# A change to a kernel

A Trainium2 kernel in Tile for eight cores. Each change is traced through the code before it is run; then its result is given, and at the end why.

## The inputs

From the reference program:

~~~python
kernel_name = 'mk_decoder_postln_d1_seqx_r4_d88e9d'
~~~

The reference program's inputs, by name, type and shape, before any split over the cores:

~~~text
x: bfloat16 [4, 512, 256]
ctx_1024: bfloat16 [4, 64, 256]
L0_attn_wq: bfloat16 [256, 256]
L0_attn_wk: bfloat16 [256, 256]
L0_attn_wv: bfloat16 [256, 256]
L0_attn_wo: bfloat16 [256, 256]
L0_xattn_wq: bfloat16 [256, 256]
L0_xattn_bq: bfloat16 [256]
L0_xattn_wk: bfloat16 [256, 256]
L0_xattn_bk: bfloat16 [256]
L0_xattn_wv: bfloat16 [256, 256]
L0_xattn_bv: bfloat16 [256]
L0_xattn_wo: bfloat16 [256, 256]
L0_xattn_bo: bfloat16 [256]
L0_ffn_router_w: bfloat16 [256, 8]
L0_ffn_router_b: bfloat16 [8]
L0_ffn_w1: bfloat16 [8, 256, 256]
L0_ffn_b1: bfloat16 [8, 256]
L0_ffn_w2: bfloat16 [8, 256, 256]
L0_ffn_b2: bfloat16 [8, 256]
~~~

## The kernel

This version passes the check below.

~~~python
import ml_dtypes
import numpy as np
import concourse.bass as bass
import concourse.tile as tile
from concourse import mybir
F32 = mybir.dt.float32
BF16 = mybir.dt.bfloat16
ALU = mybir.AluOpType
AF = mybir.ActivationFunctionType
AX = mybir.AxisListType
PSUM = bass.MemoryType.PSUM
NEG = -30000.0
PICKED = -1.0e30
def input_shard_spec():
    return {
        "x": (("core_a", "core_b"), None, None),
        "ctx_1024": (("core_a", "core_b"), None, None),
        "L0_attn_wq": ("hbm", None),
        "L0_attn_wk": ("hbm", None),
        "L0_attn_wv": ("hbm", None),
    }
C_ID, C_CT, C_M1, C_M2, C_TRI, C_IOTA, C_RA, C_MB, C_MC, C_SB, C_SC, C_TROW = (
    0, 128, 256, 384, 512, 640, 768, 774, 779, 797, 809, 817)
C_I64 = 817 + 512
C_N = C_I64 + 128
def _constants():
    k = np.arange(128)[:, None]
    q = np.arange(128)[None, :]
    cb = np.zeros((128, C_N), np.float32)
    cb[:, C_ID:C_ID + 128] = k == q
    cb[:, C_CT:C_CT + 128] = np.where(k > q, NEG, 0.0)
    lt = (k < q).astype(np.float32)
    cb[:, C_M1:C_M1 + 128] = np.where(k == q, -1024.0, 1.0 - lt)
    cb[:, C_M2:C_M2 + 128] = np.where(k == q, -2048.0, 2 * lt)
    cb[:, C_TRI:C_TRI + 128] = lt
    cb[:, C_IOTA:C_IOTA + 128] = q + 1
    cb[:, C_RA:C_RA + 6] = [1, -1, 0, 2, 1, 0]
    for j in range(4):
        r = 32 * j + 16
        cb[r, C_MB] = 4
        cb[r + 1, C_MB] = 512
        cb[r + 2, C_MB + 1 + j] = 4
        for g in range(2):
            cb[r, C_MC + 9 * g] = 4
            cb[r + 1, C_MC + 9 * g] = 512
            cb[r + 2, C_MC + 9 * g + 1 + 4 * g + j] = 4
    cb[:12, C_SB:C_SB + 12] = lt[:12, :12]
    cb[:8, C_SC:C_SC + 8] = lt[:8, :8]
    cb[:, C_TROW:C_TROW + 512] = np.repeat(np.arange(4), 128)
    cb[:, C_I64:C_I64 + 128] = np.where(k == q, 64.0, 0.0)
    cf = np.zeros((128, 512 + 128 + 16), np.float32)
    cf[:, :512] = np.arange(512)
    cf[:, 512:640] = np.eye(128)
    cf[:, 640:656] = np.repeat(np.arange(4) * 128, 4)
    qp = np.zeros((128, 4, 8, 32), np.float32)
    qp[:, :, :, 16] = np.arange(128)[:, None, None]
    qp[:, :, :, 17] = np.arange(4)[None, :, None]
    qp[:, :, :, 18] = 1
    return cb.astype(ml_dtypes.bfloat16), cf, qp.astype(ml_dtypes.bfloat16).reshape(128, 1024)
def kernel(tc, ins, outs):
    nc = tc.nc
    out = outs[0]
    pid = nc.partition_id()
    half = pid % 2
    batch = pid // 2
    with (
        tc.tile_pool(name="const", bufs=1) as cpool,
        tc.tile_pool(name="wts", bufs=1) as wpool,
        tc.tile_pool(name="acts", bufs=1) as apool,
        tc.tile_pool(name="work", bufs=2) as work,
        tc.tile_pool(name="ab", bufs=2, space=PSUM) as psab,
        tc.tile_pool(name="ps", bufs=2, space=PSUM) as ps,
        tc.tile_pool(name="pst", bufs=1, space=PSUM) as pst,
        tc.tile_pool(name="pso", bufs=1, space=PSUM) as pso,
    ):
        cbn, cfn, qpn = _constants()
        cb = cpool.tile([128, C_N], BF16, name="cb")
        cf = cpool.tile([128, 656], F32, name="cf")
        q_pad = apool.tile([128, 4, 8, 32], BF16, name="q_pad")
        nc.scalar.dma_start(cb[:], nc.inline_tensor(cbn, name="const_bf")[:, :])
        nc.gpsimd.dma_start(q_pad[:].rearrange("p t h d -> p (t h d)"), nc.inline_tensor(qpn, name="const_qp")[:, :])
        nc.gpsimd.dma_start(cf[:], nc.inline_tensor(cfn, name="const_f")[:, :])
        ident = cb[:, C_ID:C_ID + 128]
        identf = cf[:, 512:640]
        ones = cpool.tile([128, 512], BF16, name="ones")
        nc.vector.memset(ones[:], 1.0)
        nhalf = cpool.tile([128, 2], F32, name="nhalf")
        nc.vector.memset(nhalf[:], -0.5)
        gm = cpool.tile([128, 8], F32, name="gm")
        nc.gpsimd.memset(gm[:], 1.0)
        nc.gpsimd.affine_select(gm[:], gm[:], pattern=[[-16, 8]], compare_op=ALU.is_ge, fill=0.0, base=0, channel_multiplier=1)
        nc.gpsimd.affine_select(gm[:], gm[:], pattern=[[16, 8]], compare_op=ALU.is_ge, fill=0.0, base=15, channel_multiplier=-1)
        oh8 = cpool.tile([8, 8, 128], BF16, name="oh8")
        nc.gpsimd.memset(oh8[:], 0.0)
        nc.gpsimd.affine_select(oh8[:], oh8[:], pattern=[[-1, 8], [0, 128]], compare_op=ALU.not_equal, fill=1.0, base=0, channel_multiplier=1)
        oh16 = cpool.tile([16, 16, 64], BF16, name="oh16")
        nc.gpsimd.memset(oh16[:], 0.0)
        nc.gpsimd.affine_select(oh16[:], oh16[:], pattern=[[-1, 16], [0, 64]], compare_op=ALU.not_equal, fill=1.0, base=0, channel_multiplier=1)
        isz = cpool.tile([128, 1], F32, name="isz")
        x_bf = apool.tile([128, 4, 256], BF16, name="x_bf")
        nc.sync.dma_start(x_bf[:], ins["x"][0].rearrange("(t p) c -> p t c", p=128))
        w3 = wpool.tile([128, 3, 256], BF16, name="w3")
        for i, n in enumerate(("wq", "wk", "wv")):
            nc.scalar.dma_start(w3[:, i, :], ins["L0_attn_" + n][:, :])
        x_own = apool.tile([128, 2, 256], BF16, name="x_own")
        nc.sync.dma_start(x_own[:], ins["x"][0, bass.ds(half * 256, 256), :].rearrange("(t p) c -> p t c", p=128))
        wo = wpool.tile([128, 2, 256], BF16, name="wo")
        nc.sync.dma_start(wo[:], ins["L0_attn_wo"][:].rearrange("(t p) c -> p t c", p=128))
        xw = {}
        for n in ("wq", "wk", "wv", "wo"):
            xw[n] = wpool.tile([128, 2, 256], BF16, name="x" + n)
            nc.sync.dma_start(xw[n][:], ins["L0_xattn_" + n].rearrange("(t p) c -> p t c", p=128))
        ctx_bf = apool.tile([64, 256], BF16, name="ctx_bf")
        nc.sync.dma_start(ctx_bf[:], ins["ctx_1024"][0])
        bq = wpool.tile([128, 2], BF16, name="bq")
        bk = wpool.tile([128, 2], BF16, name="bk")
        nc.gpsimd.dma_start(bq[:], ins["L0_xattn_bq"][:].rearrange("(t p) -> p t", p=128))
        nc.gpsimd.dma_start(bk[:], ins["L0_xattn_bk"][:].rearrange("(t p) -> p t", p=128))
        bv = wpool.tile([1, 256], BF16, name="bv")
        bo = wpool.tile([1, 256], BF16, name="bo")
        nc.gpsimd.dma_start(bv[:], ins["L0_xattn_bv"][:].unsqueeze(0))
        nc.gpsimd.dma_start(bo[:], ins["L0_xattn_bo"][:].unsqueeze(0))
        rw = wpool.tile([128, 2, 8], BF16, name="rw")
        nc.gpsimd.dma_start(rw[:], ins["L0_ffn_router_w"][:].rearrange("(t p) e -> p t e", p=128))
        rb = wpool.tile([1, 8], BF16, name="rb")
        nc.gpsimd.dma_start(rb[:], ins["L0_ffn_router_b"][:].unsqueeze(0))
        b1 = wpool.tile([128, 8, 2], BF16, name="b1")
        nc.gpsimd.dma_start(b1[:], ins["L0_ffn_b1"][:].rearrange("e (t p) -> p e t", p=128))
        b2 = wpool.tile([8, 256], BF16, name="b2")
        nc.gpsimd.dma_start(b2[:], ins["L0_ffn_b2"][:, :])
        w1 = wpool.tile([128, 8, 2, 256], BF16, name="w1")
        w2 = wpool.tile([128, 8, 2, 256], BF16, name="w2")
        def transpose_to(dst, srcs, p=128):
            pt = pst.tile([128, len(srcs), 128], BF16, name="pt", tag="pt")
            for i, s in enumerate(srcs):
                nc.tensor.transpose(pt[:, i, :p], s, ident[:p, :p])
            nc.any.tensor_copy(dst, pt[:, :, :p])
        xT = apool.tile([128, 2, 512], BF16, name="xT")
        w3T = wpool.tile([128, 2, 3, 128], BF16, name="w3T")
        ptx = psab.tile([128, 2, 4, 128], BF16, name="ptx", tag="ab")
        ptw = psab.tile([128, 2, 3, 128], BF16, name="ptw", tag="ab")
        for c in range(2):
            for t in range(4):
                nc.tensor.transpose(ptx[:, c, t, :], x_bf[:, t, c * 128:(c + 1) * 128], ident)
        nc.vector.tensor_copy(xT[:, 0, :], ptx[:, 0].rearrange("p t k -> p (t k)"))
        nc.scalar.activation(xT[:, 1, :], ptx[:, 1].rearrange("p t k -> p (t k)"), AF.Copy)
        for c in range(2):
            for i in range(3):
                nc.tensor.transpose(ptw[:, c, i, :], w3[:, i, c * 128:(c + 1) * 128], ident)
        nc.vector.tensor_copy(w3T[:, 0], ptw[:, 0])
        nc.scalar.activation(w3T[:, 1], ptw[:, 1], AF.Copy)
        k_pad = apool.tile([128, 4, 8, 32], BF16, name="k_pad")
        v_aug = apool.tile([128, 4, 8, 17], BF16, name="v_aug")
        qTm = apool.tile([128, 8, 512], BF16, name="qTm", tag="bigB")
        kT = apool.tile([128, 2, 512], BF16, name="kT")
        nc.gpsimd.memset(k_pad[:], 0.0)
        for g in range(4):
            nc.gpsimd.memset(qTm[:, 2 * g:2 * g + 2, :], 0.0)
        nc.gpsimd.memset(v_aug[:], 1.0)
        misc = pso.tile([128, 512], F32, name="misc")
        def keep_warm(n):
            for _ in range(n):
                nc.tensor.matmul(misc[:], ident, cb[:, C_TROW:C_TROW + 512], start=True, stop=True)
        y_all = apool.tile([128, 4, 24, 16], BF16, name="y_all")
        a_all = apool.tile([128, 4, 24, 16], F32, name="a_all")
        pqs = []
        for u in range(2):
            pq = psab.tile([128, 2, 512], F32, name="pq", tag="ab")
            for i in range(2):
                t = 2 * u + i
                for c in range(2):
                    nc.tensor.matmul(pq[:, i, :384], xT[:, c, t * 128:(t + 1) * 128], w3T[:, c].rearrange("p a b -> p (a b)"), start=(c == 0), stop=(c == 1))
            nc.scalar.activation(a_all[:, 2 * u:2 * u + 2].rearrange("p t a b -> p t (a b)"), pq[:, :, :384], AF.Abs)
            pqs.append(pq)
        for u in range(2):
            nc.scalar.activation(y_all[:, 2 * u:2 * u + 2].rearrange("p t a b -> p t (a b)"), pqs[u][:, :, :384], AF.Copy)
        def top2(t0, nt, lo, n, name):
            src = a_all[:, t0:t0 + nt, lo:lo + n, :]
            hi = src[:, :, :, 0:8], src[:, :, :, 8:16]
            v = nc.vector
            H = work.tile([128, nt, n, 8], F32, name="th" + name, bufs=1)
            L = work.tile([128, nt, n, 8], F32, name="tl" + name, bufs=1)
            v.tensor_tensor((H[:]), (hi[0]), (hi[1]), ALU.max)
            v.tensor_tensor((L[:]), (hi[0]), (hi[1]), ALU.min)
            w = 8
            while w > 1:
                w //= 2
                H2 = work.tile([128, nt, n, w], F32, name=f"th{name}{w}", bufs=1)
                L2 = work.tile([128, nt, n, w], F32, name=f"tl{name}{w}", bufs=1)
                M2 = work.tile([128, nt, n, w], F32, name=f"tm{name}{w}", bufs=1)
                v.tensor_tensor((M2[:]), (H[:, :, :, 0:w]), (H[:, :, :, w:2 * w]), ALU.min)
                v.tensor_tensor((L2[:]), (L[:, :, :, 0:w]), (L[:, :, :, w:2 * w]), ALU.max)
                v.tensor_tensor((H2[:]), (H[:, :, :, 0:w]), (H[:, :, :, w:2 * w]), ALU.max)
                v.tensor_tensor((L2[:]), (L2[:]), (M2[:]), ALU.max)
                H, L = H2, L2
            return H, L
        def wT(src, name):
            dst = wpool.tile([128, 2, 256], BF16, name=name)
            pt = pst.tile([128, 2, 2, 128], BF16, name="pt", tag="pt")
            for c in range(2):
                for t in range(2):
                    nc.tensor.transpose(pt[:, c, t, :], src[:, t, c * 128:(c + 1) * 128], ident)
            nc.any.tensor_copy(dst[:].rearrange("p c (t k) -> p c t k", t=2), pt[:])
            return dst
        xwT = {n: wT(xw[n], "xT" + n) for n in ("wq", "wk", "wv", "wo")}
        ctxT = apool.tile([128, 2, 64], BF16, name="ctxT")
        transpose_to(ctxT[:], [ctx_bf[:, c * 128:(c + 1) * 128] for c in range(2)], p=64)
        bqf = wpool.tile([128, 2], F32, name="bqf")
        bkf = wpool.tile([128, 2], F32, name="bkf")
        nc.vector.tensor_copy(bqf[:], bq[:])
        nc.vector.tensor_scalar(bkf[:], bk[:], 0.25, None, ALU.mult)
        kbd = apool.tile([128, 2, 8, 64], BF16, name="kbd")
        for d in range(2):
            pk = ps.tile([128, 512], F32, name="pk", tag="ps")
            for c in range(2):
                nc.tensor.matmul(pk[:, :64], xwT["wk"][:, c, d * 128:(d + 1) * 128], ctxT[:, c, :], start=(c == 0), stop=(c == 1))
            k2 = work.tile([128, 64], F32, name="k2")
            nc.scalar.activation(k2[:], pk[:, :64], AF.Identity, bias=bkf[:, d:d + 1], scale=0.25)
            nc.gpsimd.tensor_tensor(kbd[:, d], k2[:].unsqueeze(1).to_broadcast([128, 8, 64]), gm[:].unsqueeze(2).to_broadcast([128, 8, 64]), ALU.mult)
        vbd = apool.tile([128, 8, 2, 17], BF16, name="vbd")
        nc.gpsimd.memset(vbd[:], 0.0)
        nc.gpsimd.memset(vbd[0:64, :, 0, 16:17], 1.0)
        nc.gpsimd.memset(vbd[64:128, :, 1, 16:17], 1.0)
        pv = ps.tile([128, 512], F32, name="pv", tag="ps")
        for i in range(2):
            sl = slice(64 * i, 64 * i + 64)
            for c in range(2):
                nc.tensor.matmul(pv[sl, :256], ctxT[:, c, :], xwT["wv"][:, c, :], start=(c == 0), stop=False)
            nc.tensor.matmul(pv[sl, :256], ones[0:1, 0:64], bv[:], start=False, stop=True)
        for i in range(2):
            sl = slice(64 * i, 64 * i + 64)
            nc.vector.tensor_copy(vbd[sl, :, i, 0:16], pv[sl, :256].rearrange("p (a b d) -> p a b d", b=2, d=16)[:, :, i, :])
        woT = wT(wo, "woT")
        keep_warm(30)
        qs = apool.tile([128, 4, 8], F32, name="qs")
        km4 = apool.tile([128, 4, 8], F32, name="km4")
        for u in range(2):
            t0 = 2 * u
            H, L = top2(t0, 2, 0, 16, "qk")
            nc.vector.tensor_tensor(qs[:, t0:t0 + 2], H[:, :, 0:8, 0], L[:, :, 0:8, 0], ALU.add)
            nc.vector.tensor_copy(km4[:, t0:t0 + 2], H[:, :, 8:16, 0])
            keep = work.tile([128, 2, 16, 16], BF16, name="keep")
            nc.vector.tensor_tensor(keep[:], a_all[:, t0:t0 + 2, 0:16], L[:].to_broadcast([128, 2, 16, 16]), ALU.is_ge)
            nc.vector.tensor_tensor(k_pad[:, t0:t0 + 2, :, 0:16], y_all[:, t0:t0 + 2, 8:16], keep[:, :, 8:16], ALU.mult)
            nc.vector.tensor_tensor(q_pad[:, t0:t0 + 2, :, 0:16], y_all[:, t0:t0 + 2, 0:8], keep[:, :, 0:8], ALU.mult)
        for g in range(2):
            ptk = psab.tile([128, 4, 128], BF16, name="ptk", tag="ab")
            for t in range(4):
                nc.tensor.transpose(ptk[:, t, :], k_pad[:, t, 4 * g:4 * g + 4, :].rearrange("p a b -> p (a b)"), ident)
            ptq = ps.tile([128, 4, 128], BF16, name="ptq", tag="ps")
            for t in range(4):
                nc.tensor.transpose(ptq[:, t, :], q_pad[:, t, 4 * g:4 * g + 4, :].rearrange("p a b -> p (a b)"), ident)
            nc.vector.tensor_copy(kT[:, g, :].rearrange("p (t k) -> p t k", t=4), ptk[:])
            for j in range(4):
                sl = slice(32 * j, 32 * j + 32)
                dst, src = qTm[sl, 4 * g + j, :].rearrange("p (t k) -> p t k", t=4), ptq[sl]
                if j % 2 == 0:
                    nc.scalar.activation(dst, src, AF.Copy, scale=0.25)
                else:
                    nc.vector.tensor_scalar(dst, src, 0.25, None, ALU.mult)
        H, L = top2(0, 4, 16, 8, "v")
        keepv = work.tile([128, 4, 8, 16], BF16, name="keepv")
        nc.vector.tensor_tensor(keepv[:], a_all[:, :, 16:24], L[:].to_broadcast([128, 4, 8, 16]), ALU.is_ge)
        nc.vector.tensor_tensor(v_aug[:, :, :, 0:16], y_all[:, :, 16:24], keepv[:], ALU.mult)
        nc.vector.tensor_copy(w1[:, 0, 0, 0:1], kT[:, 0, 0:1])
        nc.vector.tensor_copy(w2[:, 0, 0, 0:1], kT[:, 1, 0:1])
        nc.sync.dma_start(w1[:], ins["L0_ffn_w1"][:].rearrange("e (t p) h -> p e t h", p=128))
        nc.sync.dma_start(w2[:], ins["L0_ffn_w2"][:].rearrange("e (t p) h -> p e t h", p=128))
        km = apool.tile([128, 8], F32, name="km")
        nc.vector.tensor_reduce(km[:], km4[:].rearrange("p t h -> p h t"), AX.X, ALU.max)
        pk8 = ps.tile([128, 512], F32, name="pk8", tag="ps")
        nc.tensor.transpose(pk8[:8, :128], km[:], identf)
        kmx = apool.tile([8, 1], F32, name="kmx")
        nc.vector.tensor_reduce(kmx[:], pk8[:8, :128], AX.X, ALU.max)
        kdiag = apool.tile([8, 8], F32, name="kdiag")
        nc.vector.tensor_scalar(kdiag[:], identf[:8, :8], kmx[:], None, ALU.mult)
        onef = cpool.tile([128, 128], F32, name="onef")
        nc.vector.memset(onef[:], 1.0)
        pkb = ps.tile([128, 512], F32, name="pkb", tag="ps")
        nc.tensor.matmul(pkb[:, :8], onef[0:8, :], kdiag[:], start=True, stop=True)
        bound = apool.tile([128, 4, 8], F32, name="bound")
        nc.vector.tensor_tensor(bound[:], qs[:], pkb[:, :8].unsqueeze(1).to_broadcast([128, 4, 8]), ALU.mult)
        ones128 = ones[:, 0:128]
        sA = [apool.tile([128, 1024], BF16, name=f"sA{i}") for i in range(4)]
        sE = [apool.tile([128, 512], BF16, name=f"sE{i}") for i in range(4)]
        for i in range(4):
            nc.gpsimd.memset(sA[i][:, 0:64], -1.0)
            nc.gpsimd.memset(sE[i][:, 0:64], -0.5)
            nc.gpsimd.memset(sA[i][0:64, 0:64], 1.0)
            nc.gpsimd.memset(sE[i][0:64, 0:64], 0.5)
        eps = cpool.tile([128, 2], F32, name="eps")
        nc.gpsimd.memset(eps[:, 0:1], -1e-30)
        m64 = cpool.tile([128, 1], F32, name="m64")
        nc.gpsimd.memset(m64[:], -64.0)
        i64 = cb[:, C_I64:C_I64 + 128]
        causal_t = cb[:, C_CT:C_CT + 128]
        o_own = apool.tile([128, 4, 128], BF16, name="o_own")
        cnt = [misc[:, 32 * g:32 * g + 32].rearrange("p (t h x) -> p t h x", t=4, h=4) for g in range(2)]
        pos = [misc[:, 64 + 68 * i:132 + 68 * i].rearrange("p (t d) -> p t d", t=4) for i in range(4)]
        hard = apool.tile([128, 2, 4, 4], BF16, name="hard")
        state = {}
        def stage1(pr):
            pc = ps.tile([128, 2, 256], F32, name="pc", tag="ps")
            eC = work.tile([128, 2, 256], BF16, name="eC")
            sC = work.tile([128, 2, 256], BF16, name="sC")
            eA = []
            for i in range(2):
                h = 2 * pr + i
                g, j = h // 4, h % 4
                pa = psab.tile([128, 1024], F32, name="pa", tag="ab")
                for c, dst in ((0, pa[:, 0:512]), (1, pa[:, 512:896]), (3, pa[:, 896:1024]), (2, pc[:, i, :])):
                    nc.tensor.matmul(dst, kT[:, g, c * 128:(c + 1) * 128], qTm[:, h, c * 128:512], start=(c < 2 or (c == 2 and i == 0)), stop=False, skip_group_check=True)
                    nc.tensor.matmul(dst[:, 0:128], ident, causal_t, start=False, stop=True, skip_group_check=True)
                e = work.tile([128, 1024], BF16, name="eA", bufs=4)
                b = 2 * (pr % 2) + i
                nc.scalar.activation(sA[b][:, 64:1024], pa[:, 64:1024], AF.Sign, bias=eps[:, 0:1])
                nc.vector.tensor_scalar(sE[b][:, 64:512], pa[:, 64:512], 0.0, 0.5, ALU.is_ge, ALU.subtract)
                nc.scalar.activation(e[:, 0:512], pa[:, 0:512], AF.Exp)
                nc.tensor.matmul(pa[:, 512:1024], i64, sA[b][:, 512:1024], start=False, stop=True, skip_group_check=True)
                nc.scalar.activation(e[:, 512:1024], pa[:, 512:1024], AF.Exp, bias=m64[:])
                eA.append(e)
            nc.scalar.activation(sC[:], pc[:], AF.Sign, bias=eps[:, 0:1])
            nc.tensor.matmul(pc[:].rearrange("p a b -> p (a b)"), i64, sC[:].rearrange("p a b -> p (a b)"), start=False, stop=True, skip_group_check=True)
            nc.scalar.activation(eC[:], pc[:], AF.Exp, bias=m64[:])
            state[pr] = (eA, eC, sC)
        def chunk(a, c_, i, b, c, t):
            if c == 0:
                return a[:, 128 * t:128 * t + 128]
            if c == 1:
                return a[:, 512 + 128 * (t - 1):512 + 128 * t]
            if c == 3:
                return a[:, 896:1024]
            return c_[:, i, 128 * (t - 2):128 * (t - 1)]
        def count(pr):
            eA, eC, sC = state[pr]
            for i in range(2):
                h = 2 * pr + i
                g, j = h // 4, h % 4
                b = 2 * (pr % 2) + i
                for t in range(4):
                    dst = cnt[g][:, t, j, :]
                    nc.tensor.matmul(dst, sA[b][:, 128 * t:128 * t + 128], cb[:, C_RA:C_RA + 2], start=True, stop=False)
                    nc.tensor.matmul(dst, sE[b][:, 128 * t:128 * t + 128], cb[:, C_RA + 2:C_RA + 4], start=False, stop=(t == 0))
                    for c in range(1, t + 1):
                        nc.tensor.matmul(dst, chunk(sA[b], sC, i, b, c, t), cb[:, C_RA + 4:C_RA + 6], start=False, stop=(c == t))
        def finish(pr):
            eA, eC, sC = state.pop(pr)
            for i in range(2):
                h = 2 * pr + i
                b = 2 * (pr % 2) + i
                pA = eA[i]
                rk = ps.tile([128, 512], F32, name="rk", tag="ps")
                nc.tensor.matmul(rk[:], cb[:, C_M1:C_M1 + 128], sA[b][:, 0:512], start=True, stop=False)
                nc.tensor.matmul(rk[:], cb[:, C_M2:C_M2 + 128], sE[b][:], start=False, stop=False)
                nc.tensor.matmul(rk[:, 128:512], ones128, sA[b][:, 512:896], start=False, stop=False)
                nc.tensor.matmul(rk[:, 384:512], ones128, sA[b][:, 896:1024], start=False, stop=False)
                nc.tensor.matmul(rk[:, 256:512], ones128, sC[:, i, :], start=False, stop=False)
                nc.tensor.matmul(rk[:], ones128, cb[:, C_TROW:C_TROW + 512], start=False, stop=True)
                nc.vector.scalar_tensor_tensor(pA[:, 0:512], rk[:], 0.0, eA[i][:, 0:512], ALU.is_le, ALU.mult)
                po = pos[h % 4]
                for t in range(4):
                    for c in range(t + 1):
                        nc.tensor.matmul(po[:, t, :], chunk(pA, eC, i, b, c, t), v_aug[:, c, h, :], start=(c == 0), stop=(c == t))
                rd = work.tile([128, 4], F32, name="rd")
                nc.vector.reciprocal(rd[:], po[:, :, 16])
                nc.vector.tensor_tensor(o_own[:, :, 16 * h:16 * h + 16], po[:, :, 0:16], rd[:].unsqueeze(2).to_broadcast([128, 4, 16]), ALU.mult)
        def flags(g):
            ct = work.tile([128, 4, 4], F32, name="ct")
            fl = work.tile([128, 4, 4], F32, name="fl")
            f2 = work.tile([128, 4, 4], F32, name="f2")
            bd = cf[:, 640:656].rearrange("p (t h) -> p t h", t=4)
            nc.vector.tensor_tensor(ct[:], cnt[g][:, :, :, 0], bd, ALU.add)
            nc.vector.tensor_tensor(fl[:], cnt[g][:, :, :, 1], ct[:], ALU.add)
            nc.vector.tensor_scalar(fl[:], fl[:], 0.0, None, ALU.is_lt)
            nc.vector.scalar_tensor_tensor(fl[:], ct[:], 0.0, fl[:], ALU.is_gt, ALU.max)
            nc.vector.tensor_scalar(f2[:], bound[:, :, 4 * g:4 * g + 4], 312.0, None, ALU.is_gt)
            nc.vector.tensor_tensor(hard[:, g], fl[:], f2[:], ALU.max)
        def search(name, H, n, heads, kcols, tri_c, groups):
            nk = kcols // 128
            pp = pst.tile([128, 512], F32, name="pp", tag="pt")
            nc.tensor.matmul(pp[:n, 0:1], H, ones[:, 0:1], start=True, stop=True)
            tot = work.tile([n, 128], BF16, name="tot" + name)
            nc.vector.tensor_copy(tot[:], pp[:n, 0:1].to_broadcast([n, 128]))
            pp2 = pst.tile([128, 512], F32, name="pp2", tag="pt")
            nc.tensor.matmul(pp2[:, :n], cb[:, C_TRI:C_TRI + 128], H, start=True, stop=False)
            nc.tensor.matmul(pp2[:, :n], tot[:], cb[:n, tri_c:tri_c + n], start=False, stop=True)
            slot = work.tile([128, n], BF16, name="slot" + name)
            nc.vector.scalar_tensor_tensor(slot[:], pp2[:, :n], 1.0, H, ALU.add, ALU.mult)
            G = work.tile([128, n, 128], BF16, name="G" + name, bufs=1)
            nc.vector.tensor_tensor(G[:], cb[:, C_IOTA:C_IOTA + 128].unsqueeze(1).to_broadcast([128, n, 128]), slot[:].unsqueeze(2).to_broadcast([128, n, 128]), ALU.is_equal)
            yield
            ng = len(groups)
            ph = pst.tile([128, 2, 128], F32, name="phq", tag="pt")
            for gi, g in enumerate(groups):
                for j in range(4):
                    cols = [(i, t) for i, (t, h) in enumerate(heads) if h == 4 * g + j]
                    for a, (i, t) in enumerate(cols):
                        nc.tensor.matmul(ph[32 * j:32 * j + 32, gi, :], q_pad[:, t, 4 * g + j, :], G[:, i, :], start=(a == 0), stop=(a == len(cols) - 1))
            qh = work.tile([128, 2, 128], BF16, name="qh" + name)
            nc.scalar.activation(qh[:, :ng], ph[:, :ng], AF.Copy, scale=0.25)
            nh = 4 * ng
            mc = C_MB if ng == 1 else C_MC
            pm_ = pst.tile([128, 512], F32, name="pmeta", tag="pt")
            for gi in range(ng):
                nc.tensor.matmul(pm_[:, :1 + nh], qh[:, gi, :], cb[:, mc + 9 * gi:mc + 9 * gi + 1 + nh], start=(gi == 0), stop=(gi == ng - 1))
            meta = work.tile([128, 9], F32, name="meta" + name)
            nc.vector.tensor_copy(meta[:, :1 + nh], pm_[:, :1 + nh])
            qb = work.tile([128, 1], F32, name="qb" + name)
            nc.vector.tensor_scalar(qb[:], meta[:, 0:1], 1e6, 5e5, ALU.mult, ALU.add)
            ramp = work.tile([128, kcols], F32, name="ramp" + name, bufs=1)
            nc.scalar.activation(ramp[:, :kcols], cf[:, :kcols], AF.Identity, bias=qb[:], scale=-1e6)
            psh = pst.tile([128, 512], F32, name="psh", tag="pt")
            for gi, g in enumerate(groups):
                nc.tensor.matmul(psh[:, :kcols], qh[:, gi, :], kT[:, g, :kcols], start=(gi == 0), stop=(gi == ng - 1))
            s = work.tile([128, kcols], F32, name="s" + name, bufs=1)
            nc.vector.tensor_tensor(s[:, :kcols], psh[:, :kcols], ramp[:, :kcols], ALU.min)
            yield
            buf = work.tile([128, kcols], F32, name="buf" + name, bufs=1)
            top = work.tile([128, 8, 8], F32, name="top" + name)
            for r in range(8):
                src = s if r == 0 else buf
                nc.vector.max(top[:, r, :], src[:, :kcols])
                nc.vector.match_replace(buf[:, :kcols], top[:, r, :], src[:, :kcols], PICKED)
                if r == 0:
                    nm = work.tile([128, 1], F32, name="nm" + name)
                    nc.vector.tensor_scalar(nm[:], top[:, 0, 0:1], -1.0, None, ALU.mult)
                    p = work.tile([128, kcols], BF16, name="p" + name, bufs=1)
                    nc.scalar.activation(p[:, :kcols], s[:, :kcols], AF.Exp, bias=nm[:])
                if r % 2 == 1:
                    yield
            den = work.tile([128, 1], F32, name="den" + name)
            pm = work.tile([128, kcols], BF16, name="pm" + name, bufs=1)
            nc.vector.scalar_tensor_tensor(pm[:, :kcols], buf[:, :kcols], PICKED * 0.5, p[:, :kcols], ALU.is_lt, ALU.mult, accum_out=den[:])
            pt = pst.tile([128, 4, 128], BF16, name="pt", tag="pt")
            for c in range(nk):
                nc.tensor.transpose(pt[:, c, :], pm[:, c * 128:(c + 1) * 128], ident)
            pmT = work.tile([128, 4, 128], BF16, name="pmT" + name, bufs=1)
            nc.scalar.activation(pmT[:, :nk], pt[:, :nk], AF.Copy)
            hs = work.tile([128, 8], F32, name="hs" + name)
            nc.vector.reciprocal(den[:], den[:])
            nc.vector.tensor_scalar(hs[:, :nh], meta[:, 1:1 + nh], den[:], None, ALU.mult)
            pv = pst.tile([128, 8, 16], F32, name="pvh", tag="pt")
            h0 = 4 * groups[0]
            for c in range(nk):
                nc.tensor.matmul(pv[:, :nh, :], pmT[:, c, :], v_aug[:, c, h0:h0 + nh, 0:16], start=(c == 0), stop=(c == nk - 1))
            oh_ = work.tile([128, 8, 16], BF16, name="oh" + name)
            nc.vector.tensor_tensor(oh_[:, :nh, :], pv[:, :nh, :], hs[:, :nh].unsqueeze(2).to_broadcast([128, nh, 16]), ALU.mult)
            sc = work.tile([128, kcols], BF16, name="sc" + name, bufs=1)
            nc.vector.tensor_scalar(sc[:, :kcols], cf[:, :kcols], meta[:, 0:1], None, ALU.is_equal)
            pad = pst.tile([128, 4, 8, 16], F32, name="pad", tag="pt")
            for t in sorted({t for t, _ in heads}):
                nc.tensor.matmul(pad[:, t, :nh, :], sc[:, 128 * t:128 * t + 128], oh_[:, :nh, :], start=True, stop=True)
            hm_ = hard[:].bitcast(mybir.dt.uint16)
            for g in groups:
                for t in sorted({t for t, _ in heads}):
                    gi = 4 * (g - groups[0])
                    nc.vector.copy_predicated(
                        o_own[:, t, 64 * g:64 * g + 64].rearrange("p (h d) -> p h d", h=4),
                        hm_[:, g, t, :].unsqueeze(2).to_broadcast([128, 4, 16]),
                        pad[:, t, gi:gi + 4, :])
            yield
        def step(*its):
            for it in its:
                next(it, None)
        hB = [[(t, 4 * g + j) for t in (1, 2, 3) for j in range(4)] for g in range(2)]
        hC = [(0, h) for h in range(8)]
        stage1(0)
        stage1(1)
        count(0)
        finish(0)
        count(1)
        finish(1)
        flags(0)
        sB0 = search("B0", hard[:, 0, 1:4, :].rearrange("p t h -> p (t h)"), 12, hB[0], 512, C_SB, (0,))
        stage1(2)
        step(sB0)
        count(2)
        step(sB0)
        finish(2)
        stage1(3)
        step(sB0, sB0)
        count(3)
        flags(1)
        sB1 = search("B1", hard[:, 1, 1:4, :].rearrange("p t h -> p (t h)"), 12, hB[1], 512, C_SB, (1,))
        hardC = apool.tile([128, 8], BF16, name="hardC")
        nc.vector.tensor_copy(hardC[:].rearrange("p (g h) -> p g h", g=2), hard[:, :, 0, :])
        sC_ = search("Cx", hardC[:], 8, hC, 128, C_SC, (0, 1))
        step(sB1, sC_, sB0, sB1, sC_)
        finish(3)
        for _ in range(8):
            step(sB0, sB1, sC_)
        oT_own = apool.tile([128, 512], BF16, name="oT_own")
        transpose_to(oT_own[:].rearrange("p (t k) -> p t k", t=4), [o_own[:, t, :] for t in range(4)])
        oT_all = apool.tile([128, 8, 512], BF16, name="oT_all", tag="bigA")
        with tc.collective(replica_groups=[list(range(8))], shared_outs=[oT_all[:]], sems=1) as cc:
            inc = cc.remote_dma_broadcast_einops(oT_all[:], oT_own[:], remote_sem=cc.sems[0], repeat="R p f -> S p R f")
            cc.wait_inc(cc.sems[0], inc, acquire=[oT_all[:]])
        oT = apool.tile([128, 2, 256], BF16, name="oT")
        nc.vector.tensor_copy(
            oT[:].unsqueeze(1).unsqueeze(3),
            oT_all[:].rearrange("p (b s) (h t) -> p b s h t", b=4, h=2)[:, bass.ds(batch, 1), :, bass.ds(half, 1), :],
        )
        def layernorm(y, dst, dst_bf=None):
            st = work.tile([128, 6], F32, name="st")
            mv = work.tile([128, 2], F32, name="mv")
            nc.vector.bn_stats(st[:], y)
            nc.vector.bn_aggr(mv[:], st[:])
            rs = work.tile([128, 1], F32, name="rs")
            nc.gpsimd.tensor_scalar(rs[:], mv[:, 1:2], 1e-5, 1.0, ALU.add, ALU.mult)
            nc.gpsimd.tensor_tensor(rs[:], rs[:], nhalf[:, 0:1], ALU.pow)
            nc.vector.tensor_scalar(dst, y, mv[:, 0:1], rs[:], ALU.subtract, ALU.mult)
        x1 = apool.tile([128, 2, 256], F32, name="x1")
        x1b = apool.tile([128, 2, 256], BF16, name="x1b")
        for t in range(2):
            pa = ps.tile([128, 512], F32, name="pa", tag="ps")
            for c in range(2):
                nc.tensor.matmul(pa[:, :256], oT[:, c, t * 128:(t + 1) * 128], woT[:, c, :], start=(c == 0), stop=(c == 1))
            y1 = work.tile([128, 256], F32, name="y1")
            nc.vector.tensor_tensor(y1[:], pa[:, :256], x_own[:, t, :], ALU.add)
            layernorm(y1[:], x1[:, t, :])
            nc.scalar.activation(x1b[:, t, :], x1[:, t, :], AF.Copy)
        x1T = apool.tile([128, 2, 256], BF16, name="x1T")
        for c in range(2):
            transpose_to(x1T[:, c, :].rearrange("p (t k) -> p t k", t=2), [x1b[:, t, c * 128:(c + 1) * 128] for t in range(2)])
        q2T = apool.tile([128, 2, 256], BF16, name="q2T")
        for d in range(2):
            pq = ps.tile([128, 512], F32, name="pq", tag="ps")
            for c in range(2):
                nc.tensor.matmul(pq[:, :256], xwT["wq"][:, c, d * 128:(d + 1) * 128], x1T[:, c, :], start=(c == 0), stop=(c == 1))
            nc.scalar.activation(q2T[:, d, :], pq[:, :256], AF.Identity, bias=bqf[:, d:d + 1])
        m2T = apool.tile([16, 256], BF16, name="m2T")
        for t in range(2):
            mx = work.tile([128, 16], F32, name="mx")
            for d in range(2):
                psr = ps.tile([128, 512], F32, name="psr", tag="ps")
                nc.tensor.matmul(psr[:], q2T[:, d, t * 128:(t + 1) * 128], kbd[:, d].rearrange("p a b -> p (a b)"), start=True, stop=True)
                nc.vector.tensor_reduce(mx[:, 8 * d:8 * d + 8], psr[:].rearrange("p (a b) -> p a b", a=8), AX.X, ALU.max)
            mb = work.tile([128, 16], BF16, name="mb")
            nc.vector.tensor_scalar(mb[:], mx[:], -1.0, None, ALU.mult)
            pt = pst.tile([128, 4, 128], BF16, name="pt", tag="pt")
            nc.tensor.transpose(pt[:16, 0, :], mb[:], ident)
            nc.vector.tensor_copy(m2T[:, t * 128:(t + 1) * 128], pt[:16, 0, :])
        p2 = apool.tile([128, 8, 256], BF16, name="p2")
        for pr in range(8):
            d = pr // 4
            psc = ps.tile([128, 512], F32, name="psc", tag="ps")
            nc.tensor.matmul(psc[:, :256], kbd[:, d, 2 * (pr % 4):2 * (pr % 4) + 2, :].rearrange("p a b -> p (a b)"), q2T[:, d, :], start=True, stop=False)
            nc.tensor.matmul(psc[:, :256], oh16[:, 2 * pr:2 * pr + 2, :].rearrange("p a b -> p (a b)"), m2T[:], start=False, stop=True)
            nc.scalar.activation(p2[:, pr, :], psc[:, :256], AF.Exp)
        o2 = apool.tile([128, 2, 256], BF16, name="o2")
        for t in range(2):
            po2 = ps.tile([128, 16, 17], F32, name="po2", tag="ps")
            for pr in range(8):
                nc.tensor.matmul(po2[:, 2 * pr:2 * pr + 2, :].rearrange("p a b -> p (a b)"), p2[:, pr, t * 128:(t + 1) * 128], vbd[:, pr].rearrange("p a b -> p (a b)"), start=True, stop=True)
            rd = work.tile([128, 16], F32, name="rd")
            nc.vector.reciprocal(rd[:], po2[:, :, 16])
            nc.vector.tensor_tensor(o2[:, t, :].rearrange("p (h d) -> p h d", h=16), po2[:, :, 0:16], rd[:].unsqueeze(2).to_broadcast([128, 16, 16]), ALU.mult)
        o2T = apool.tile([128, 2, 256], BF16, name="o2T")
        for c in range(2):
            transpose_to(o2T[:, c, :].rearrange("p (t k) -> p t k", t=2), [o2[:, t, c * 128:(c + 1) * 128] for t in range(2)])
        x2 = apool.tile([128, 2, 256], F32, name="x2")
        for t in range(2):
            pa = ps.tile([128, 512], F32, name="pa", tag="ps")
            for c in range(2):
                nc.tensor.matmul(pa[:, :256], o2T[:, c, t * 128:(t + 1) * 128], xwT["wo"][:, c, :], start=(c == 0), stop=False)
            nc.tensor.matmul(pa[:, :256], ones[0:1, 0:128], bo[:], start=False, stop=True)
            y1 = work.tile([128, 256], F32, name="y1")
            nc.vector.tensor_tensor(y1[:], pa[:, :256], x1[:, t, :], ALU.add)
            layernorm(y1[:], x2[:, t, :])
        x2Tf = apool.tile([128, 2, 256], F32, name="x2Tf")
        x2T = apool.tile([128, 2, 256], BF16, name="x2T")
        for c in range(2):
            ptf = ps.tile([128, 512], F32, name="ptf", tag="ps")
            for t in range(2):
                nc.tensor.transpose(ptf[:, t * 128:(t + 1) * 128], x2[:, t, c * 128:(c + 1) * 128], identf)
            nc.vector.tensor_copy(x2Tf[:, c, :], ptf[:, :256])
            nc.scalar.activation(x2T[:, c, :], ptf[:, :256], AF.Copy)
        rwf = wpool.tile([128, 2, 8], F32, name="rwf")
        nc.vector.tensor_copy(rwf[:], rw[:])
        rbf = wpool.tile([1, 8], F32, name="rbf")
        nc.vector.tensor_copy(rbf[:], rb[:])
        wm = apool.tile([128, 2, 8], F32, name="wm")
        psum_s = misc[0:8, 0:2]
        oh = {}
        for t in range(2):
            pl = ps.tile([128, 512], F32, name="pl", tag="ps")
            for c in range(2):
                nc.tensor.matmul(pl[:, :8], x2Tf[:, c, t * 128:(t + 1) * 128], rwf[:, c, :], start=(c == 0), stop=False)
            nc.tensor.matmul(pl[:, :8], onef[0:1, :], rbf[:], start=False, stop=True)
            lg = work.tile([128, 8], F32, name="lg")
            nc.vector.tensor_copy(lg[:], pl[:, :8])
            t8 = work.tile([128, 8], F32, name="t8")
            nc.vector.max(t8[:], lg[:])
            e2 = work.tile([128, 1], F32, name="e2")
            df = work.tile([128, 1], F32, name="df")
            nc.vector.tensor_tensor(df[:], t8[:, 1:2], t8[:, 0:1], ALU.subtract)
            nc.scalar.activation(e2[:], df[:], AF.Exp)
            g1 = work.tile([128, 1], F32, name="g1")
            nc.vector.tensor_scalar(g1[:], e2[:], 1.0, None, ALU.add)
            nc.vector.reciprocal(g1[:], g1[:])
            g2 = work.tile([128, 1], F32, name="g2")
            nc.vector.tensor_tensor(g2[:], g1[:], e2[:], ALU.mult)
            oh[t, 0] = apool.tile([128, 8], F32, name=f"oh{t}0")
            oh[t, 1] = apool.tile([128, 8], F32, name=f"oh{t}1")
            nc.vector.tensor_scalar(oh[t, 0][:], lg[:], t8[:, 0:1], g1[:], ALU.is_equal, ALU.mult)
            nc.vector.tensor_scalar(oh[t, 1][:], lg[:], t8[:, 1:2], g2[:], ALU.is_equal, ALU.mult)
            nc.vector.tensor_tensor(wm[:, t, :], oh[t, 0][:], oh[t, 1][:], ALU.add)
        for i in range(2):
            for t in range(2):
                nc.tensor.matmul(psum_s[:, i:i + 1], oh[t, i][:], onef[:, 0:1], start=(t == 0), stop=(t == 1))
        sums = apool.tile([8, 2], F32, name="sums")
        nc.vector.tensor_copy(sums[:], psum_s)
        all_sums = apool.tile([8, 8, 2], F32, name="all_sums")
        with tc.collective(replica_groups=[list(range(8))], shared_outs=[all_sums[:]], sems=1) as cc:
            inc = cc.remote_dma_broadcast_einops(all_sums[:], sums[:], remote_sem=cc.sems[0], repeat="R p f -> S p R f")
            cc.wait_inc(cc.sems[0], inc, acquire=[all_sums[:]])
        tot = apool.tile([8, 2], F32, name="tot")
        nc.vector.tensor_reduce(tot[:], all_sums[:].rearrange("p r i -> p i r"), AX.X, ALU.add)
        rank_row = nc.inline_tensor(__import__("numpy").array([[1.0] * 8] + [[0.0] * 8] * 7, dtype="float32"), name="is_rank0")
        flag = apool.tile([8, 1], F32, name="flag")
        nc.sync.dma_start(flag[:], rank_row[bass.ds(pid, 1), :].rearrange("a p -> p a"))
        nc.vector.tensor_scalar(tot[:], tot[:], flag[:], None, ALU.mult)
        nc.vector.tensor_tensor(wm[0:8, 0, 0:2], wm[0:8, 0, 0:2], tot[:], ALU.add)
        wmb = apool.tile([128, 2, 8], BF16, name="wmb")
        nc.vector.tensor_scalar(wmb[:], wm[:], 320.0, None, ALU.min)
        wmT = apool.tile([8, 256], BF16, name="wmT")
        pt = pst.tile([128, 4, 128], BF16, name="pt", tag="pt")
        for t in range(2):
            nc.tensor.transpose(pt[:8, t, :], wmb[:, t, :], ident)
        nc.vector.tensor_copy(wmT[:].rearrange("p (t k) -> p t k", t=2), pt[:8, 0:2, :])
        b1f = wpool.tile([128, 8, 2], F32, name="b1f")
        nc.vector.tensor_copy(b1f[:], b1[:])
        hm = apool.tile([128, 8, 2, 256], BF16, name="hm", tag="bigB")
        for e in range(8):
            pb = ps.tile([128, 512], F32, name="pb", tag="ps")
            nc.tensor.matmul(pb[:, :256], oh8[:, e, :], wmT[:], start=True, stop=True)
            wb = work.tile([128, 256], BF16, name="wb")
            nc.scalar.activation(wb[:], pb[:, :256], AF.Copy)
            xin = work.tile([128, 2, 256], BF16, name="xin")
            nc.vector.tensor_tensor(xin[:], x2T[:], wb[:].unsqueeze(1).to_broadcast([128, 2, 256]), ALU.mult)
            ph = ps.tile([128, 2, 256], F32, name="ph", tag="ps")
            for hc in range(2):
                for c in range(2):
                    nc.tensor.matmul(ph[:, hc, :], w1[:, e, c, hc * 128:(hc + 1) * 128], xin[:, c, :], start=(c == 0), stop=(c == 1))
            hh = work.tile([128, 2, 256], BF16, name="hh")
            for hc in range(2):
                nc.scalar.activation(hh[:, hc, :], ph[:, hc, :], AF.Gelu, bias=b1f[:, e, hc:hc + 1])
            nc.vector.tensor_tensor(hm[:, e], hh[:], wb[:].unsqueeze(1).to_broadcast([128, 2, 256]), ALU.mult)
        fin = apool.tile([128, 2, 256], BF16, name="fin")
        for t in range(2):
            pf = ps.tile([128, 512], F32, name="pf", tag="ps")
            tk = slice(t * 128, (t + 1) * 128)
            for e in range(8):
                for hc in range(2):
                    nc.tensor.matmul(pf[:, :256], hm[:, e, hc, tk], w2[:, e, hc, :], start=(e == 0 and hc == 0), stop=False)
            nc.tensor.matmul(pf[:, :256], wmT[:, tk], b2[:], start=False, stop=True)
            y1 = work.tile([128, 256], F32, name="y1")
            nc.vector.tensor_tensor(y1[:], pf[:, :256], x2[:, t, :], ALU.add)
            layernorm(y1[:], fin[:, t, :])
        every = apool.tile([128, 8, 512], BF16, name="every", tag="bigA")
        with tc.collective(replica_groups=[list(range(8))], shared_outs=[every[:]], sems=1) as cc:
            inc = cc.remote_dma_broadcast_einops(every[:], fin[:].rearrange("p t c -> p (t c)"), remote_sem=cc.sems[0], repeat="R p f -> S p R f")
            cc.wait_inc(cc.sems[0], inc, acquire=[every[:]])
        ov = out[:].rearrange("b (s t p) c -> p (b s) t c", p=128, t=2)
        ev = every[:].rearrange("p r (t c) -> p r t c", t=2)
        for i in range(4):
            eng = (nc.sync, nc.scalar)[i % 2]
            eng.dma_start(ov[:, 2 * i:2 * i + 2], ev[:, 2 * i:2 * i + 2])
~~~

## The check

Each version is built for the chip and then run in the instruction-level simulator with its race detector on. The run must end, and the outputs must be finite and agree with the reference within bounds. A version can fail by a data race, a semaphore race, a deadlock, NaN or inf, wrong values, a read of memory that it has not written, or a refusal by the build. The simulator fills memory that was never written with NaN and refuses most reads of bytes that still belong to an earlier tile. Tile gives a tile its slot at its first write; tiles of one tag take their slots in the order in which the code first writes them, while other ready work may be reordered; a deadlock over slots is found when the kernel is built.

## Change 1, to the kernel above

~~~diff
--- before.py
+++ after.py
@@ -22,7 +22,9 @@
 C_ID, C_CT, C_M1, C_M2, C_TRI, C_IOTA, C_RA, C_MB, C_MC, C_SB, C_SC, C_TROW = (
     0, 128, 256, 384, 512, 640, 768, 774, 779, 797, 809, 817)
 C_I64 = 817 + 512
-C_N = C_I64 + 128
+C_M2B = C_I64 + 128
+C_RB = C_M2B + 128
+C_N = C_RB + 2
 def _constants():
     k = np.arange(128)[:, None]
     q = np.arange(128)[None, :]
@@ -47,6 +49,8 @@
     cb[:12, C_SB:C_SB + 12] = lt[:12, :12]
     cb[:8, C_SC:C_SC + 8] = lt[:8, :8]
     cb[:, C_TROW:C_TROW + 512] = np.repeat(np.arange(4), 128)
+    cb[:, C_M2B:C_M2B + 128] = np.where(k == q, -1024.0, lt)
+    cb[:, C_RB:C_RB + 2] = [0, 1]
     cb[:, C_I64:C_I64 + 128] = np.where(k == q, 64.0, 0.0)
     cf = np.zeros((128, 512 + 128 + 16), np.float32)
     cf[:, :512] = np.arange(512)
@@ -243,7 +247,8 @@
             nc.vector.tensor_tensor(keep[:], a_all[:, t0:t0 + 2, 0:16], L[:].to_broadcast([128, 2, 16, 16]), ALU.is_ge)
             nc.vector.tensor_tensor(k_pad[:, t0:t0 + 2, :, 0:16], y_all[:, t0:t0 + 2, 8:16], keep[:, :, 8:16], ALU.mult)
             nc.vector.tensor_tensor(q_pad[:, t0:t0 + 2, :, 0:16], y_all[:, t0:t0 + 2, 0:8], keep[:, :, 0:8], ALU.mult)
-        for g in range(2):
+        keep_warm(8)
+        def transposed_qk(g):
             ptk = psab.tile([128, 4, 128], BF16, name="ptk", tag="ab")
             for t in range(4):
                 nc.tensor.transpose(ptk[:, t, :], k_pad[:, t, 4 * g:4 * g + 4, :].rearrange("p a b -> p (a b)"), ident)
@@ -258,14 +263,11 @@
                     nc.scalar.activation(dst, src, AF.Copy, scale=0.25)
                 else:
                     nc.vector.tensor_scalar(dst, src, 0.25, None, ALU.mult)
+        transposed_qk(0)
         H, L = top2(0, 4, 16, 8, "v")
         keepv = work.tile([128, 4, 8, 16], BF16, name="keepv")
         nc.vector.tensor_tensor(keepv[:], a_all[:, :, 16:24], L[:].to_broadcast([128, 4, 8, 16]), ALU.is_ge)
         nc.vector.tensor_tensor(v_aug[:, :, :, 0:16], y_all[:, :, 16:24], keepv[:], ALU.mult)
-        nc.vector.tensor_copy(w1[:, 0, 0, 0:1], kT[:, 0, 0:1])
-        nc.vector.tensor_copy(w2[:, 0, 0, 0:1], kT[:, 1, 0:1])
-        nc.sync.dma_start(w1[:], ins["L0_ffn_w1"][:].rearrange("e (t p) h -> p e t h", p=128))
-        nc.sync.dma_start(w2[:], ins["L0_ffn_w2"][:].rearrange("e (t p) h -> p e t h", p=128))
         km = apool.tile([128, 8], F32, name="km")
         nc.vector.tensor_reduce(km[:], km4[:].rearrange("p t h -> p h t"), AX.X, ALU.max)
         pk8 = ps.tile([128, 512], F32, name="pk8", tag="ps")
@@ -314,7 +316,12 @@
                 e = work.tile([128, 1024], BF16, name="eA", bufs=4)
                 b = 2 * (pr % 2) + i
                 nc.scalar.activation(sA[b][:, 64:1024], pa[:, 64:1024], AF.Sign, bias=eps[:, 0:1])
-                nc.vector.tensor_scalar(sE[b][:, 64:512], pa[:, 64:512], 0.0, 0.5, ALU.is_ge, ALU.subtract)
+                if pr < 2:
+                    nc.vector.tensor_scalar(sE[b][:, 64:512], pa[:, 64:512], 0.0, 0.5, ALU.is_ge, ALU.subtract)
+                else:
+                    nc.scalar.activation(sE[b][:, 64:512], pa[:, 64:512], AF.Sign, bias=eps[:, 1:2])
+                    nc.gpsimd.memset(sE[b][:, 0:64], -1.0)
+                    nc.gpsimd.memset(sE[b][0:64, 0:64], 1.0)
                 nc.scalar.activation(e[:, 0:512], pa[:, 0:512], AF.Exp)
                 nc.tensor.matmul(pa[:, 512:1024], i64, sA[b][:, 512:1024], start=False, stop=True, skip_group_check=True)
                 nc.scalar.activation(e[:, 512:1024], pa[:, 512:1024], AF.Exp, bias=m64[:])
@@ -340,7 +347,7 @@
                 for t in range(4):
                     dst = cnt[g][:, t, j, :]
                     nc.tensor.matmul(dst, sA[b][:, 128 * t:128 * t + 128], cb[:, C_RA:C_RA + 2], start=True, stop=False)
-                    nc.tensor.matmul(dst, sE[b][:, 128 * t:128 * t + 128], cb[:, C_RA + 2:C_RA + 4], start=False, stop=(t == 0))
+                    nc.tensor.matmul(dst, sE[b][:, 128 * t:128 * t + 128], cb[:, C_RA + 2:C_RA + 4] if pr < 2 else cb[:, C_RB:C_RB + 2], start=False, stop=(t == 0))
                     for c in range(1, t + 1):
                         nc.tensor.matmul(dst, chunk(sA[b], sC, i, b, c, t), cb[:, C_RA + 4:C_RA + 6], start=False, stop=(c == t))
         def finish(pr):
@@ -351,7 +358,8 @@
                 pA = eA[i]
                 rk = ps.tile([128, 512], F32, name="rk", tag="ps")
                 nc.tensor.matmul(rk[:], cb[:, C_M1:C_M1 + 128], sA[b][:, 0:512], start=True, stop=False)
-                nc.tensor.matmul(rk[:], cb[:, C_M2:C_M2 + 128], sE[b][:], start=False, stop=False)
+                m2 = C_M2 if pr < 2 else C_M2B
+                nc.tensor.matmul(rk[:], cb[:, m2:m2 + 128], sE[b][:], start=False, stop=False)
                 nc.tensor.matmul(rk[:, 128:512], ones128, sA[b][:, 512:896], start=False, stop=False)
                 nc.tensor.matmul(rk[:, 384:512], ones128, sA[b][:, 896:1024], start=False, stop=False)
                 nc.tensor.matmul(rk[:, 256:512], ones128, sC[:, i, :], start=False, stop=False)
@@ -464,21 +472,27 @@
                 next(it, None)
         hB = [[(t, 4 * g + j) for t in (1, 2, 3) for j in range(4)] for g in range(2)]
         hC = [(0, h) for h in range(8)]
+        nc.vector.tensor_copy(w1[:, 0, 0, 0:1], kT[:, 0, 0:1])
+        nc.vector.tensor_copy(w2[:, 0, 0, 0:1], kT[:, 0, 0:1])
+        nc.sync.dma_start(w1[:], ins["L0_ffn_w1"][:].rearrange("e (t p) h -> p e t h", p=128))
+        nc.sync.dma_start(w2[:], ins["L0_ffn_w2"][:].rearrange("e (t p) h -> p e t h", p=128))
         stage1(0)
+        transposed_qk(1)
         stage1(1)
         count(0)
         finish(0)
+        stage1(2)
         count(1)
-        finish(1)
         flags(0)
         sB0 = search("B0", hard[:, 0, 1:4, :].rearrange("p t h -> p (t h)"), 12, hB[0], 512, C_SB, (0,))
-        stage1(2)
+        step(sB0)
+        finish(1)
+        step(sB0)
+        stage1(3)
         step(sB0)
         count(2)
+        finish(2)
         step(sB0)
-        finish(2)
-        stage1(3)
-        step(sB0, sB0)
         count(3)
         flags(1)
         sB1 = search("B1", hard[:, 1, 1:4, :].rearrange("p t h -> p (t h)"), 12, hB[1], 512, C_SB, (1,))
~~~

### Trace

1. The hunks in order.
 - `C_N` grows from 1457 to 1587 through `C_M2B = C_I64 + 128` (1457) and `C_RB` (1585). `_constants` fills both ranges.
 - `keep_warm(8)` is added, so eight more matmuls write `misc`.
 - The `for g in range(2)` transposes become `transposed_qk(g)`. Call 0 keeps its place, and call 1 follows `stage1(0)`. The tags touched are "ab" and "ps"; the buffers are `kT` and `qTm`.
 - The `w1`/`w2` prefetch moves below the generator setup, and both touches now read `kT[:, 0, 0:1]`.
 - In `stage1`, pairs 2 and 3 write `sE` by a ScalarE Sign with bias `eps[:, 1:2]`, followed by two gpsimd memsets of columns 0:64.
 - `count` and `finish` choose `C_RB` and `C_M2B` for `pr >= 2`.
 - The schedule changes: `stage1(2)` precedes `count(1)`, `finish(1)` follows a step of `sB0`, and `stage1(3)` precedes `count(2)`.

2. Constants: do the new ranges overlap others? `C_I64` covers 1329..1456, `C_M2B` covers 1457..1584, and `C_RB` covers 1585..1586. The total is 1587, and both the `cb` tile and the inline tensor use `C_N`. The growth is 260 bytes per partition. The values 1, 0 and -1024 are exact in bf16, and the ranges are disjoint.

3. Is the algebra preserved for `pr >= 2`? Before, `sE` held ±0.5 with M2 diagonal -2048 and `2 * lt`, giving ∓1024 and ±lt. With ±1 values, a diagonal of -1024 and `lt` give the same products. For the count, 0.5 times `[0, 2]` equals 1 times `[0, 1]`. Columns 0:64 were ±0.5 and are rewritten to -1.0, then 1.0 on partitions 0:64. The scaling agrees, provided that the Sign yields ±1 with ties counted as positive, as `is_ge` did. That depends on the bias.

4. Who writes `eps[:, 1:2]` before the Sign reads it? The tile is `eps = cpool.tile([128, 2], F32, name="eps")`. The only write to it is `nc.gpsimd.memset(eps[:, 0:1], -1e-30)`, which is column 0, bytes 0..3 of each partition. `m64` is a separate tile with its own memset. No hunk adds a write to column 1.
 - Trip `pr = 0`: `pr < 2`, so the vector `tensor_scalar` runs, and the other Signs use `eps[:, 0:1]`.
 - Trip `pr = 1`: the same.
 - Trip `pr = 2`, i = 0, b = 0: `nc.scalar.activation(sE[b][:, 64:512], pa[:, 64:512], AF.Sign, bias=eps[:, 1:2])` is issued, and the [128,1] pointer operand reads bytes 4..7 of each partition of `eps`.
 - Trip `pr = 3`: the same read for b = 2 and 3.
 Could an earlier tile have left a value there? `cpool` has `bufs=1`, and every tile in it has its own name, so this slot is not reused from another tile of its tag. Those bytes are therefore unwritten in this run. The simulator fills them with NaN.

5. What follows from that read? The Trainium skill's page on ScalarE states that the affine `fma(x, scale, bias)` is applied before the lookup, and that NaN of the result is a special case with a per-function constant. By that affine, a NaN bias would make every one of the 448 columns of the argument NaN. If that passed on, `sE[0][:, 64:512]` would feed `count(2)` and the `rk` matmul in `finish(2)`. The read itself is the origin, and it happens on any schedule.

6. Do earlier places in the new order fail sooner? `sA[0]`, `sA[1]`, `sE[0]` and `sE[1]` are rewritten by `stage1(2)`; their readers `count(0)` and `finish(0)` stand before it in the text, so Tile's tracked dependencies order the overwrite. `stage1(3)` rewrites b = 2, 3 after `count(1)` and `finish(1)`. That holds.

7. Slots: `eA` has `bufs=4`, so `stage1(2)` takes the two slots of pair 0, which `finish(0)` released. `stage1(3)` takes those of pair 1 after `finish(1)`. `eC` and `sC` have two slots each; the live pairs are 1 and 2, then 2 and 3. No third pair is ever live.

8. PSUM: `stage1(0)` uses "ab" for two `pa` tiles and "ps" for `pc`. `transposed_qk(1)` takes one "ab" slot after the first `pa` is drained, and one "ps" slot beside `pc`. Its copies to `kT[:, 1]` and `qTm` heads 4..7 are read only from `stage1(2)` on, since heads 0..3 have g = 0. The search for B0 reads `kT[:, 0]`. No cycle forms: every new holder waits only on earlier instructions.

9. Is `misc` disturbed by `keep_warm(8)`? It writes all 512 columns with `start=True, stop=True`, before any `cnt` or `pos` group opens. `flags(0)` reads `cnt[0]`, filled by `count(0)` and `count(1)`, both of which precede it. This one closes at `count(1)` before `flags(0)`.

10. The generator: `sB0` has seven yields: one after `G`, one after `s`, four in the loop, one at the end. It takes four steps before `count(3)`, one in the mixed `step`, and the rest in the loop of eight. `copy_predicated` into `o_own` lies in the seventh step, after `finish(0)` and `finish(1)` wrote heads 0..3. Each `pst` tile is drained within its step, so the single "pt" slot is not held over a yield.

11. The moved prefetch: the touches write one column of `w1` and `w2` from `kT[:, 0]`, which `transposed_qk(0)` wrote, and the DMAs overwrite them in tracked order. The memsets on `sE` columns 0:64 and the Sign on 64:512 are disjoint, and gpsimd touches SBUF only.

12. Weighing: the only certain fault is the bias operand `eps[:, 1:2]`, which no line writes, met first in `stage1(2)`. It should appear as a read of never-written memory. The same bytes would show as NaN if the simulator reported only the value, so E is the close alternative. The schedule changes hold. The forecast is a failure by an unwritten read.

Verdict before the run: it reads memory that it has not written, or goes out of bounds (chance of passing: 3 in 100).

### Result

The version read memory that it had not written, or went out of bounds.

~~~text
concourse.bass_interp.WorkerFailure: Worker process crashed during simulation: 1 (exit code 1), 2 (exit code 1), 3 (exit code 1), 4 (exit code 1), 5 (exit code 1), 6 (exit code 1), 7 (exit code 1), 8 (exit code 1)
Worker 1 raised RuntimeError: Attempt to read data for sbuf tensor eps_490 (id: 104) accessed memory that's uninitialized
(The other workers' errors are in this exception's `raised`, and on stderr.)
~~~

## Trying a fix

Step 4 found this fault: tensor `eps_490` in worker 1's message is `eps`, whose column 1 has no writer. A repair can supply a tiny positive bias there, 1e-30, so that exact-zero scores give +1 as `is_ge` did; copying column 0's -1e-30 would turn those ties negative.

~~~diff
--- before.py
+++ after.py
@@ -293,4 +293,5 @@
         eps = cpool.tile([128, 2], F32, name="eps")
         nc.gpsimd.memset(eps[:, 0:1], -1e-30)
+        nc.gpsimd.memset(eps[:, 1:2], 1e-30)
         m64 = cpool.tile([128, 1], F32, name="m64")
         nc.gpsimd.memset(m64[:], -64.0)
~~~

The added memset fills bytes 4..7 of each partition before any Sign reads them, and it needs no further space. Zero becomes +1 and ordinary scores keep their sign, so the constants -1024, `lt` and `[0, 1]` reproduce the old products. The remaining risk is a wrong order in the new schedule that the early stop hid. Steps 6 to 10 leave little room for one. Chance of passing: 91 in 100.

The patched version passed the check.

The run confirms that with column 1 written, change 1 passes as a whole in the simulator; the patched version was not run on a chip. The patch cures the fault: it supplies the missing value and leaves the new schedule in place, giving up no overlap and no part of the change. No run tested the rescaled constants, the later `transposed_qk(1)` or the moved prefetch alone.

## Why change 1 failed

The deciding rule is that the memory a bias operand reads must be written before the read, and a write counts for the bytes it covers, not for the whole tile; the first part comes from the check. Before the change, each Sign took its bias from column 0, the one column filled, so the empty column did no harm.

A chip could be harmed too. By the Trainium skill's ScalarE page, the bias is added to every element before the lookup, so leftover SBUF bytes would enter each of these Signs, and through `sE` the counts and rank sums. How wrong the outputs would be depends on those bytes.

The trace in hindsight. The forecast before the first run was right, and by the real cause, which step 4 decided. The recounted numbers hold: 1587 columns, 260 added bytes, 448 Sign columns, seven yields, four steps of `sB0` before `count(3)`. Step 3 rightly left the tie at zero to hang on the bias. The result settles step 12's open choice between an unwritten read and a NaN: the simulator stopped at the read. The patched version keeps the rest of the change, and its pass agrees with steps 6 to 11 on slots, `misc`, the generator and the moved prefetch, though it tests none of them alone.

To carry over. When a change reads a part of an existing tile that nothing read before, such as another column of a small constant tile, look for a write to those very bytes, since a tile with one column filled is not a tile that is filled.
